# Sync-queue loop that builds the rotated field copies, and the tensor engine's look-ahead list of spread matmuls, in a three-layer CIN plus MLP kernel

A Trainium2 kernel in raw Bass, reviewed for correctness before it was run.

## The reference

~~~python
import numpy as np
import jax
import jax.numpy as jnp
def _softmax(x, axis=-1):
    return jax.nn.softmax(x, axis=axis)
def _gelu(x):
    return jax.nn.gelu(x, approximate=True)
def _silu(x):
    return jax.nn.silu(x)
def _sigmoid(x):
    return jax.nn.sigmoid(x)
def _layernorm(x, axis=-1, eps=1e-05):
    m = jnp.mean(x, axis=axis, keepdims=True)
    v = jnp.var(x, axis=axis, keepdims=True)
    return (x - m) / jnp.sqrt(v + eps)
def _scatter_add(tgt, idx, src, axis=0):
    return tgt.at[idx].add(src)
def _segment_sum(src, seg, n):
    return jax.ops.segment_sum(src, seg, n)
kernel_name = 'mk_dlrm_tower_d1_rec_r8_1a7abc'
def setup_inputs(seed: int=0):
    np.random.seed(seed)
    _w = jnp.asarray
    def _rec_inputs():
        import jax
        import jax.numpy as jnp
        _tk = jax.random.key(seed)
        dense_ctx = jax.random.normal(jax.random.fold_in(_tk, 190), (512, 16), jnp.float32)
        ids = jnp.stack([jax.random.randint(jax.random.fold_in(_tk, 200 + f), (512,), 0, v, jnp.int32) for f, v in enumerate([12500, 12500, 1250, 1250, 1000, 1000, 1250, 125000, 12500, 1250, 1250, 1000, 1250, 1250, 125000, 1000, 12500, 1250, 1250, 125000, 125000, 1250, 12500, 12500, 125000, 12500, 12500, 12500, 1250, 125000, 12500, 125000, 1000, 1000, 125000, 1250, 125000, 125000, 12500])], axis=1)
        tbl_0 = 0.05 * jax.random.normal(jax.random.fold_in(_tk, 500 + 0), (12500, 16), jnp.float32)
        tbl_1 = 0.05 * jax.random.normal(jax.random.fold_in(_tk, 500 + 1), (12500, 16), jnp.float32)
        tbl_2 = 0.05 * jax.random.normal(jax.random.fold_in(_tk, 500 + 2), (1250, 16), jnp.float32)
        tbl_3 = 0.05 * jax.random.normal(jax.random.fold_in(_tk, 500 + 3), (1250, 16), jnp.float32)
        tbl_4 = 0.05 * jax.random.normal(jax.random.fold_in(_tk, 500 + 4), (1000, 16), jnp.float32)
        tbl_5 = 0.05 * jax.random.normal(jax.random.fold_in(_tk, 500 + 5), (1000, 16), jnp.float32)
        tbl_6 = 0.05 * jax.random.normal(jax.random.fold_in(_tk, 500 + 6), (1250, 16), jnp.float32)
        tbl_7 = 0.05 * jax.random.normal(jax.random.fold_in(_tk, 500 + 7), (125000, 16), jnp.float32)
        tbl_8 = 0.05 * jax.random.normal(jax.random.fold_in(_tk, 500 + 8), (12500, 16), jnp.float32)
        tbl_9 = 0.05 * jax.random.normal(jax.random.fold_in(_tk, 500 + 9), (1250, 16), jnp.float32)
        tbl_10 = 0.05 * jax.random.normal(jax.random.fold_in(_tk, 500 + 10), (1250, 16), jnp.float32)
        tbl_11 = 0.05 * jax.random.normal(jax.random.fold_in(_tk, 500 + 11), (1000, 16), jnp.float32)
        tbl_12 = 0.05 * jax.random.normal(jax.random.fold_in(_tk, 500 + 12), (1250, 16), jnp.float32)
        tbl_13 = 0.05 * jax.random.normal(jax.random.fold_in(_tk, 500 + 13), (1250, 16), jnp.float32)
        tbl_14 = 0.05 * jax.random.normal(jax.random.fold_in(_tk, 500 + 14), (125000, 16), jnp.float32)
        tbl_15 = 0.05 * jax.random.normal(jax.random.fold_in(_tk, 500 + 15), (1000, 16), jnp.float32)
        tbl_16 = 0.05 * jax.random.normal(jax.random.fold_in(_tk, 500 + 16), (12500, 16), jnp.float32)
        tbl_17 = 0.05 * jax.random.normal(jax.random.fold_in(_tk, 500 + 17), (1250, 16), jnp.float32)
        tbl_18 = 0.05 * jax.random.normal(jax.random.fold_in(_tk, 500 + 18), (1250, 16), jnp.float32)
        tbl_19 = 0.05 * jax.random.normal(jax.random.fold_in(_tk, 500 + 19), (125000, 16), jnp.float32)
        tbl_20 = 0.05 * jax.random.normal(jax.random.fold_in(_tk, 500 + 20), (125000, 16), jnp.float32)
        tbl_21 = 0.05 * jax.random.normal(jax.random.fold_in(_tk, 500 + 21), (1250, 16), jnp.float32)
        tbl_22 = 0.05 * jax.random.normal(jax.random.fold_in(_tk, 500 + 22), (12500, 16), jnp.float32)
        tbl_23 = 0.05 * jax.random.normal(jax.random.fold_in(_tk, 500 + 23), (12500, 16), jnp.float32)
        tbl_24 = 0.05 * jax.random.normal(jax.random.fold_in(_tk, 500 + 24), (125000, 16), jnp.float32)
        tbl_25 = 0.05 * jax.random.normal(jax.random.fold_in(_tk, 500 + 25), (12500, 16), jnp.float32)
        tbl_26 = 0.05 * jax.random.normal(jax.random.fold_in(_tk, 500 + 26), (12500, 16), jnp.float32)
        tbl_27 = 0.05 * jax.random.normal(jax.random.fold_in(_tk, 500 + 27), (12500, 16), jnp.float32)
        tbl_28 = 0.05 * jax.random.normal(jax.random.fold_in(_tk, 500 + 28), (1250, 16), jnp.float32)
        tbl_29 = 0.05 * jax.random.normal(jax.random.fold_in(_tk, 500 + 29), (125000, 16), jnp.float32)
        tbl_30 = 0.05 * jax.random.normal(jax.random.fold_in(_tk, 500 + 30), (12500, 16), jnp.float32)
        tbl_31 = 0.05 * jax.random.normal(jax.random.fold_in(_tk, 500 + 31), (125000, 16), jnp.float32)
        tbl_32 = 0.05 * jax.random.normal(jax.random.fold_in(_tk, 500 + 32), (1000, 16), jnp.float32)
        tbl_33 = 0.05 * jax.random.normal(jax.random.fold_in(_tk, 500 + 33), (1000, 16), jnp.float32)
        tbl_34 = 0.05 * jax.random.normal(jax.random.fold_in(_tk, 500 + 34), (125000, 16), jnp.float32)
        tbl_35 = 0.05 * jax.random.normal(jax.random.fold_in(_tk, 500 + 35), (1250, 16), jnp.float32)
        tbl_36 = 0.05 * jax.random.normal(jax.random.fold_in(_tk, 500 + 36), (125000, 16), jnp.float32)
        tbl_37 = 0.05 * jax.random.normal(jax.random.fold_in(_tk, 500 + 37), (125000, 16), jnp.float32)
        tbl_38 = 0.05 * jax.random.normal(jax.random.fold_in(_tk, 500 + 38), (12500, 16), jnp.float32)
        _rk = jax.random.fold_in(_tk, 7)
        W_top1 = 0.05 * jax.random.normal(jax.random.fold_in(_tk, 801), (400, 512), jnp.float32)
        W_top2 = 0.0441942 * jax.random.normal(jax.random.fold_in(_tk, 802), (512, 256), jnp.float32)
        W_top3 = 0.0625 * jax.random.normal(jax.random.fold_in(_tk, 803), (256, 1), jnp.float32)
        b_top1 = jnp.zeros((512,), jnp.float32)
        b_top2 = jnp.zeros((256,), jnp.float32)
        return (dense_ctx, ids, tbl_0, tbl_1, tbl_2, tbl_3, tbl_4, tbl_5, tbl_6, tbl_7, tbl_8, tbl_9, tbl_10, tbl_11, tbl_12, tbl_13, tbl_14, tbl_15, tbl_16, tbl_17, tbl_18, tbl_19, tbl_20, tbl_21, tbl_22, tbl_23, tbl_24, tbl_25, tbl_26, tbl_27, tbl_28, tbl_29, tbl_30, tbl_31, tbl_32, tbl_33, tbl_34, tbl_35, tbl_36, tbl_37, tbl_38, W_top1, b_top1, W_top2, b_top2, W_top3)
    dense_ctx, ids, tbl_0, tbl_1, tbl_2, tbl_3, tbl_4, tbl_5, tbl_6, tbl_7, tbl_8, tbl_9, tbl_10, tbl_11, tbl_12, tbl_13, tbl_14, tbl_15, tbl_16, tbl_17, tbl_18, tbl_19, tbl_20, tbl_21, tbl_22, tbl_23, tbl_24, tbl_25, tbl_26, tbl_27, tbl_28, tbl_29, tbl_30, tbl_31, tbl_32, tbl_33, tbl_34, tbl_35, tbl_36, tbl_37, tbl_38, W_top1, b_top1, W_top2, b_top2, W_top3 = _rec_inputs()
    def _L0_rec_setup():
        import jax, jax.numpy as jnp
        import numpy as np
        B, F0, D = (512, 39, 16)
        CIN = [128, 128, 128]
        def _cin_layer(X0, Xi, W, b):
            H = W.shape[0]
            F0_, Fi = (X0.shape[1], Xi.shape[1])
            Wr = W.reshape(H, F0_, Fi)
            return jnp.einsum('hjk,bjd,bkd->bhd', Wr, X0, Xi) + b[None, :, None]
        key = jax.random.key(seed)
        ks = jax.random.split(key, 4)
        x = jax.random.normal(ks[0], (B, F0, D), dtype=jnp.float32)
        fields = [F0] + CIN
        inp = {'embedded_features': x}
        for i in range(len(CIN)):
            cin = F0 * fields[i]
            cout = fields[i + 1]
            kw = jax.random.fold_in(ks[1], i)
            inp[f'W{i}'] = jax.random.normal(kw, (cout, cin), dtype=jnp.float32) / np.sqrt(cin)
            inp[f'b{i}'] = jnp.zeros((cout,), dtype=jnp.float32)
        return inp
    _L0_rec_all = _L0_rec_setup()
    _L0_rec_in = {k: v for k, v in _L0_rec_all.items() if k in ('W0', 'b0', 'W1', 'b1', 'W2', 'b2')}
    del _L0_rec_all
    return {'dense_ctx': dense_ctx, 'ids': ids, 'tbl_0': tbl_0, 'tbl_1': tbl_1, 'tbl_2': tbl_2, 'tbl_3': tbl_3, 'tbl_4': tbl_4, 'tbl_5': tbl_5, 'tbl_6': tbl_6, 'tbl_7': tbl_7, 'tbl_8': tbl_8, 'tbl_9': tbl_9, 'tbl_10': tbl_10, 'tbl_11': tbl_11, 'tbl_12': tbl_12, 'tbl_13': tbl_13, 'tbl_14': tbl_14, 'tbl_15': tbl_15, 'tbl_16': tbl_16, 'tbl_17': tbl_17, 'tbl_18': tbl_18, 'tbl_19': tbl_19, 'tbl_20': tbl_20, 'tbl_21': tbl_21, 'tbl_22': tbl_22, 'tbl_23': tbl_23, 'tbl_24': tbl_24, 'tbl_25': tbl_25, 'tbl_26': tbl_26, 'tbl_27': tbl_27, 'tbl_28': tbl_28, 'tbl_29': tbl_29, 'tbl_30': tbl_30, 'tbl_31': tbl_31, 'tbl_32': tbl_32, 'tbl_33': tbl_33, 'tbl_34': tbl_34, 'tbl_35': tbl_35, 'tbl_36': tbl_36, 'tbl_37': tbl_37, 'tbl_38': tbl_38, 'W_top1': W_top1, 'b_top1': b_top1, 'W_top2': W_top2, 'b_top2': b_top2, 'W_top3': W_top3, 'L0_rec_W0': _L0_rec_in['W0'], 'L0_rec_b0': _L0_rec_in['b0'], 'L0_rec_W1': _L0_rec_in['W1'], 'L0_rec_b1': _L0_rec_in['b1'], 'L0_rec_W2': _L0_rec_in['W2'], 'L0_rec_b2': _L0_rec_in['b2']}
def reference(dense_ctx, ids, tbl_0, tbl_1, tbl_2, tbl_3, tbl_4, tbl_5, tbl_6, tbl_7, tbl_8, tbl_9, tbl_10, tbl_11, tbl_12, tbl_13, tbl_14, tbl_15, tbl_16, tbl_17, tbl_18, tbl_19, tbl_20, tbl_21, tbl_22, tbl_23, tbl_24, tbl_25, tbl_26, tbl_27, tbl_28, tbl_29, tbl_30, tbl_31, tbl_32, tbl_33, tbl_34, tbl_35, tbl_36, tbl_37, tbl_38, W_top1, b_top1, W_top2, b_top2, W_top3, L0_rec_W0, L0_rec_b0, L0_rec_W1, L0_rec_b1, L0_rec_W2, L0_rec_b2):
    import jax
    import jax.numpy as jnp
    def _L0_rec_ref(embedded_features, W0, b0, W1, b1, W2, b2):
        import jax, jax.numpy as jnp
        import numpy as np
        B, F0, D = (512, 39, 16)
        CIN = [128, 128, 128]
        def _cin_layer(X0, Xi, W, b):
            H = W.shape[0]
            F0_, Fi = (X0.shape[1], Xi.shape[1])
            Wr = W.reshape(H, F0_, Fi)
            return jnp.einsum('hjk,bjd,bkd->bhd', Wr, X0, Xi) + b[None, :, None]
        X0 = embedded_features
        Ws = [(W0, b0), (W1, b1), (W2, b2)]
        Xi = X0
        res = []
        for W, b in Ws:
            Xi = _cin_layer(X0, Xi, W, b)
            res.append(Xi.sum(axis=2))
        return jnp.concatenate(res, axis=1)
    e = jnp.stack([tbl_0[ids[:, 0]], tbl_1[ids[:, 1]], tbl_2[ids[:, 2]], tbl_3[ids[:, 3]], tbl_4[ids[:, 4]], tbl_5[ids[:, 5]], tbl_6[ids[:, 6]], tbl_7[ids[:, 7]], tbl_8[ids[:, 8]], tbl_9[ids[:, 9]], tbl_10[ids[:, 10]], tbl_11[ids[:, 11]], tbl_12[ids[:, 12]], tbl_13[ids[:, 13]], tbl_14[ids[:, 14]], tbl_15[ids[:, 15]], tbl_16[ids[:, 16]], tbl_17[ids[:, 17]], tbl_18[ids[:, 18]], tbl_19[ids[:, 19]], tbl_20[ids[:, 20]], tbl_21[ids[:, 21]], tbl_22[ids[:, 22]], tbl_23[ids[:, 23]], tbl_24[ids[:, 24]], tbl_25[ids[:, 25]], tbl_26[ids[:, 26]], tbl_27[ids[:, 27]], tbl_28[ids[:, 28]], tbl_29[ids[:, 29]], tbl_30[ids[:, 30]], tbl_31[ids[:, 31]], tbl_32[ids[:, 32]], tbl_33[ids[:, 33]], tbl_34[ids[:, 34]], tbl_35[ids[:, 35]], tbl_36[ids[:, 36]], tbl_37[ids[:, 37]], tbl_38[ids[:, 38]]], axis=1)
    z = _L0_rec_ref(e, L0_rec_W0, L0_rec_b0, L0_rec_W1, L0_rec_b1, L0_rec_W2, L0_rec_b2)
    z = z.reshape(z.shape[0], -1)
    h = jnp.concatenate([z, dense_ctx], axis=1)
    h = jnp.maximum(h @ W_top1 + b_top1, 0.0)
    h = jnp.maximum(h @ W_top2 + b_top2, 0.0)
    y = h @ W_top3
    return y
_drawn_inputs = setup_inputs
def setup_inputs(seed=0):
    import zlib
    import numpy as np
    out = dict(_drawn_inputs(seed))
    spreads = {'b_top1': (0.0, 0.1),
     'b_top2': (0.0, 0.1),
     'L0_rec_b0': (0.0, 0.1),
     'L0_rec_b1': (0.0, 0.1),
     'L0_rec_b2': (0.0, 0.1)}
    factors = {'tbl_0': 8.0,
     'tbl_1': 6.044,
     'tbl_2': 5.394,
     'tbl_3': 6.985,
     'tbl_4': 8.0,
     'tbl_5': 8.0,
     'tbl_6': 8.0,
     'tbl_7': 6.726,
     'tbl_8': 8.0,
     'tbl_9': 8.0,
     'tbl_10': 8.0,
     'tbl_11': 7.367,
     'tbl_12': 8.0,
     'tbl_13': 8.0,
     'tbl_14': 4.554,
     'tbl_15': 5.588,
     'tbl_16': 8.0,
     'tbl_17': 8.0,
     'tbl_18': 8.0,
     'tbl_19': 5.905,
     'tbl_20': 7.37,
     'tbl_21': 8.0,
     'tbl_22': 8.0,
     'tbl_23': 8.0,
     'tbl_24': 8.0,
     'tbl_25': 7.112,
     'tbl_26': 6.147,
     'tbl_27': 8.0,
     'tbl_28': 8.0,
     'tbl_29': 8.0,
     'tbl_30': 6.398,
     'tbl_31': 6.661,
     'tbl_32': 8.0,
     'tbl_33': 6.108,
     'tbl_34': 8.0,
     'tbl_35': 7.383,
     'tbl_36': 8.0,
     'tbl_37': 6.614,
     'tbl_38': 8.0,
     'L0_rec_W0': 3.207}
    for name, (base, spread) in spreads.items():
        noise = np.random.default_rng([zlib.crc32(name.encode()), seed]).standard_normal(out[name].shape)
        drawn = base * np.exp(spread * noise) if base else spread * noise
        out[name] = jnp.asarray(drawn.astype(out[name].dtype))
    for name, factor in factors.items():
        out[name] = (out[name] * factor).astype(out[name].dtype)
    return out
~~~

## The kernel before

This version deadlocked:

~~~text
DeadlockException: Deadlock detected!
simulate(): machine quiescent with 29 timeline(s) still parked — deadlock:
  core 0 I-2353: parked on DeviceAcquire { device: Engine { engine: PE, component: WAIT_STAGE }, role: OTHER, parts: DeviceParts { mask: 65535, mode: 0 } }
  core 0 I-2353: parked on SemWait { wait: SyncWait { sync_type: semaphore, id: 130, ant_name: Some("prod_ready"), wait_mode: sem_ge_imm, wait_value: Some(735), wait_reg: None }, receive_overhead_ns: 29 }
  core 0 I-2355: parked on DeviceAcquire { device: Engine { engine: PE, component: WAIT_STAGE }, role: OTHER, parts: DeviceParts { mask: 65535, mode: 0 } }
  core 0 I-2356: parked on DeviceAcquire { device: Engine { engine: PE, component: WAIT_STAGE }, role: OTHER, parts: DeviceParts { mask: 65535, mode: 0 } }
  core 0 I-2357: parked on DeviceAcquire { device: Engine { engine: PE, component: WAIT_STAGE }, role: OTHER, parts: DeviceParts { mask: 65535, mode: 0 } }
  core 0 I-2358: parked on DeviceAcquire { device: Engine { engine: PE, component: WAIT_STAGE }, role: OTHER, parts: DeviceParts { mask: 65535, mode: 0 } }
  core 0 I-2359: parked on DeviceAcquire { device: Engine { engine: PE, component: WAIT_STAGE }, role: OTHER, parts: DeviceParts { mask: 65535, mode: 0 } }
  core 0 I-2361: parked on DeviceAcquire { device: Engine { engine: PE, component: WAIT_STAGE }, role: OTHER, parts: DeviceParts { mask: 65535, mode: 0 } }
[cut]
~~~

~~~python
from contextlib import ExitStack
import numpy as np
import concourse.bass as bass
from concourse import mybir
F32 = mybir.dt.float32
BF16 = mybir.dt.bfloat16
I32 = mybir.dt.int32
U32 = mybir.dt.uint32
ALU = mybir.AluOpType
ACT = mybir.ActivationFunctionType
AX = mybir.AxisListType
P = 128
B, F, D, H = 512, 39, 16, 128
PARTS = 3
FI, FO = 4, -(-F // 4)
FP = FI * FO
KX = PARTS * FP
CB = P // FI
COLS = CB * D
CHUNKS = B // CB
GB = 8
GROUPS = CB // GB
R0 = F + 1
K0 = 3 * R0
T0 = (F // 2 + 1 + 2) // 3
ROTW = P + F - 1
HID1, HID2, DENSE = 512, 256, 16
XRING = 4
C_ROT, C_SEL, C_FI, C_B, C_MASK = 0, ROTW, ROTW + K0, ROTW + K0 + FI, ROTW + K0 + FI + CB
C_ID = C_MASK + GB
C_ALL = C_ID + P
L0_AFTER = (3, 8, 13, 18, 23, 28, 33)
STEPS_NEXT = []
for _s in range(F):
    STEPS_NEXT.append((1, _s))
    if _s in L0_AFTER:
        STEPS_NEXT.append((0, L0_AFTER.index(_s)))
STEPS_LAST = [(1, s) for s in range(F)]
PE_SHIFTS = (1, 20, 37)
DMA_SHIFTS = [s for s in range(1, F) if s not in PE_SHIFTS]
RING = 7
NSTEP = len(STEPS_NEXT)
SPREADS = sum(not layer or k in PE_SHIFTS for layer, k in STEPS_NEXT)
assert NSTEP % 2 == 0 and SPREADS % 2 == 0 and len(DMA_SHIFTS) % RING == 0
TURN_AFTER, CYC_AFTER, LAY_AFTER, G_AFTER = 2, 5, 12, (10, 15, 21, 26)
def first_step(c):
    return T0 + NSTEP * c
def is_spread(layer, k):
    return not layer or k in PE_SHIFTS
def first_spread(c):
    return T0 + SPREADS * c
def wait_done(engine, semaphore, count):
    if not (isinstance(count, int) and count <= 0):
        engine.wait_ge(semaphore, count)
def build(nc, a):
    ctx = ExitStack()
    with ctx:
        def sb(name, shape, dt=F32):
            return ctx.enter_context(nc.sbuf_tensor(name, shape, dt))
        def ps(name, shape=(P, 512), dt=F32):
            return ctx.enter_context(nc.psum_tensor(name, list(shape), dt))
        def sem(name):
            return ctx.enter_context(nc.semaphore(name))
        const = sb("const", [P, C_ALL])
        rot = sb("rot", [KX, ROTW], BF16)
        sel = sb("sel", [KX, K0], BF16)
        pick = sb("pick", [P, CB], BF16)
        rows = sb("rows", [P, CHUNKS, FO], I32)
        first_row = sb("first_row", [P, FO], I32)
        emb = sb("emb", [P, 2, FO * D])
        rest = sb("rest", [P, FO * D])
        narrow = sb("narrow", [P, D, PARTS, FO], BF16)
        parts = sb("parts", [P, 2, D, KX], BF16)
        xs = sb("xs", [KX, XRING, COLS], BF16)
        x0cyc = sb("x0cyc", [P, 2, COLS])
        turned = sb("turned", [P, RING, COLS])
        w0 = sb("w0", [K0, T0, H])
        w1 = sb("w1", [P, F, H])
        w2 = sb("w2", [P, F, H])
        x0a = sb("x0a", [K0, COLS])
        x1 = sb("x1", [P, 2, COLS])
        x2 = sb("x2", [P, COLS])
        x2t = sb("x2t", [P, GROUPS, H])
        diag = sb("diag", [P, GROUPS, GB, F])
        prod = sb("prod", [P, 2, COLS])
        gram = sb("gram", [P, F, B])
        z = sb("z", [P, 3, B])
        wt1 = sb("wt1", [P, 3, HID1])
        wt1d = sb("wt1d", [DENSE, HID1])
        dense = sb("dense", [DENSE, B])
        wt2 = sb("wt2", [P, HID1 // P, HID2])
        wt3 = sb("wt3", [P, HID2 // P])
        bias = sb("bias", [P, 3])
        bias2d = sb("bias2d", [P, 1])
        bt1 = sb("bt1", [P, HID1 // P])
        bt2 = sb("bt2", [P, HID2 // P])
        y = sb("y", [1, B])
        w0ab = sb("w0ab", [K0, 2, T0 * H])
        h1, h2 = turned[:, 0:4, :], turned[:, 4:6, :]
        spread = [ps("spread0"), ps("spread1")]
        acc0, acc1 = ps("acc0"), ps("acc1")
        misc0, misc1 = ps("misc0"), ps("misc1")
        gps = [ps("gps0"), ps("gps1")]
        ids_in, const_in, w0_in, w1_in, w2_in = (sem(n) for n in ("ids_in", "const_in", "w0_in", "w1_in", "w2_in"))
        bias_in, mlp_in, out_done = sem("bias_in"), sem("mlp_in"), sem("out_done")
        gathered = [sem(f"gathered{i}") for i in range(2)]
        turned_in = [sem(f"turned_in{i}") for i in range(RING)]
        bias2d_ready = sem("bias2d_ready")
        const_ready = sem("const_ready")
        w0_ready = sem("w0_ready")
        rows_ready = sem("rows_ready")
        split_step = sem("split_step")
        parts_ready = sem("parts_ready")
        lay_done, xs_ready = sem("lay_done"), sem("xs_ready")
        cyc_done, cyc_ready = sem("cyc_done"), sem("cyc_ready")
        base_done, x0a_ready = sem("base_done"), sem("x0a_ready")
        spread_ready = sem("spread_ready")
        prod_ready = sem("prod_ready")
        main_done = sem("main_done")
        x1_ready, x2_ready = sem("x1_ready"), sem("x2_ready")
        x0t_done, diag_ready = sem("x0t_done"), sem("diag_ready")
        x2t_done, x2t_ready = sem("x2t_done"), sem("x2t_ready")
        g_done, g_ready = sem("g_done"), sem("g_ready")
        z_sums = sem("z_sums")
        tail_mm, tail_act = sem("tail_mm"), sem("tail_act")
        def chunk_cols(c):
            return xs[:, bass.ds(c & (XRING - 1), 1), :].rearrange("p c n -> p (c n)")
        def ring(buf, c):
            return buf[:, bass.ds(c & 1, 1), :].rearrange("p c n -> p (c n)")
        block = ctx.enter_context(nc.Block())
        @block.sync
        def _(sp):
            sp.dma_start(rows[:, :, :], a["ids"]).then_inc(ids_in, 16)
            sp.dma_start(first_row[:, :], a["first_row"]).then_inc(ids_in, 16)
            sp.dma_start(const[:, :], a["const"]).then_inc(const_in, 16)
            sp.dma_start(w0ab[:, :, :], a["w0ab"]).then_inc(w0_in, 16)
            for i in range(3):
                sp.dma_start(bias[:, i:i + 1], a[f"b{i}"].rearrange("(p o) -> p o", o=1)).then_inc(bias_in, 16)
            sp.dma_start(w1[:, :, :], a["w1"]).then_inc(w1_in, 16)
            def free_slot(c, i, steps):
                if i >= RING:
                    return first_step(c) + steps.index((1, DMA_SHIFTS[i - RING])) + 1
                if isinstance(c, int) and c == 0:
                    return 0
                return first_step(c - 1) + STEPS_NEXT.index((1, DMA_SHIFTS[i - RING])) + 1
            def turn_chunk(c, steps):
                at, ready, free = (c & 1) * COLS, c + 1, free_slot(c, 0, steps)
                if not isinstance(c, int):
                    at, ready, free = sp.snap(at), sp.snap(ready), sp.snap(free)
                src = x0cyc[:, :, :].rearrange("p c n -> p (c n)")[:, bass.ds(at, COLS)]
                sp.wait_ge(cyc_ready, ready)
                for i, s in enumerate(DMA_SHIFTS):
                    slot = i % RING
                    wait_done(sp, prod_ready, free_slot(c, i, steps) if i else free)
                    n = (P - s) // 16 * 16
                    again = (n + s) % F
                    sp.dma_start(turned[0:n, slot, :], src[s:s + n, :]).then_inc(turned_in[slot], 16)
                    sp.dma_start(turned[n:P, slot, :], src[again:again + P - n, :]).then_inc(turned_in[slot], 16)
            turn_chunk(0, STEPS_NEXT)
            sp.dma_start(w2[:, :, :], a["w2"]).then_inc(w2_in, 16)
            sp.dma_start(wt1[:, :, :], a["W_top1"][0:3 * H, :].rearrange("(i p) n -> p i n", p=P)).then_inc(mlp_in, 16)
            sp.dma_start(wt1d[:, :], a["W_top1"][3 * H:, :]).then_inc(mlp_in, 16)
            sp.dma_start(dense[:, :], a["dense_t"]).then_inc(mlp_in, 16)
            sp.dma_start(wt2[:, :, :], a["W_top2"].rearrange("(i p) n -> p i n", p=P)).then_inc(mlp_in, 16)
            sp.dma_start(wt3[:, :], a["w_top3"]).then_inc(mlp_in, 16)
            sp.dma_start(bt1[:, :], a["b_top1"]).then_inc(mlp_in, 16)
            sp.dma_start(bt2[:, :], a["b_top2"]).then_inc(mlp_in, 16)
            with sp.Fori(1, CHUNKS - 1) as c:
                turn_chunk(c, STEPS_NEXT)
            turn_chunk(CHUNKS - 1, STEPS_LAST)
            sp.wait_ge(tail_act, 8)
            sp.dma_start(a["out"].rearrange("b o -> o b"), y[:, :]).then_inc(out_done, 16)
            sp.wait_ge(out_done, 16)
        @block.gpsimd
        def _(pool):
            def gather(c, buf):
                for fo in range(FO):
                    pool.indirect_dma_start(
                        emb[:, buf, fo * D:(fo + 1) * D], None, a["tables"],
                        bass.IndirectOffsetOnAxis(ap=rows[:, c, fo:fo + 1].bitcast(U32), axis=0),
                    ).then_inc(gathered[buf], 16)
            def split(c, buf):
                pool.wait_ge(gathered[buf], 16 * FO * (c // 2 + 1))
                e = emb[:, buf, :].rearrange("p (f d) -> p d f", d=D)
                left = rest[:, :].rearrange("p (d f) -> p d f", d=D)
                if c:
                    pool.wait_ge(parts_ready, c)
                pool.tensor_copy(narrow[:, :, 0, :], e).then_inc(split_step, 1)
                pool.wait_ge(split_step, 4 * c + 1)
                pool.tensor_tensor(left, e, narrow[:, :, 0, :], ALU.subtract).then_inc(split_step, 1)
                pool.wait_ge(split_step, 4 * c + 2)
                pool.tensor_copy(narrow[:, :, 1, :], left).then_inc(split_step, 1)
                pool.wait_ge(split_step, 4 * c + 3)
                pool.tensor_tensor(narrow[:, :, 2, :], left, narrow[:, :, 1, :], ALU.subtract).then_inc(split_step, 1)
                pool.wait_ge(split_step, 4 * c + 4)
                if c >= 2:
                    pool.wait_ge(lay_done, c - 1)
                n = D * PARTS * FO
                wide = narrow[:, :, :, :].rearrange("p d a (f o) -> p (d a f) o", o=1).to_broadcast([P, n, FI])
                mask = const[:, C_FI:C_FI + FI].rearrange("p (o f) -> p o f", o=1).to_broadcast([P, n, FI])
                pool.tensor_tensor(parts[:, buf].rearrange("p d (m f) -> p (d m) f", f=FI), wide, mask,
                                   ALU.mult).then_inc(parts_ready, 1)
            pool.wait_ge(ids_in, 2 * 16)
            base = first_row[:, :].rearrange("p (o f) -> p o f", o=1).to_broadcast([P, CHUNKS, FO])
            pool.tensor_tensor(rows[:, :, :], rows[:, :, :], base, ALU.add).then_inc(rows_ready, 1)
            pool.wait_ge(rows_ready, 1)
            gather(0, 0)
            pool.wait_ge(const_in, 16)
            for c in range(CHUNKS):
                if c + 1 < CHUNKS:
                    if c:
                        pool.wait_ge(split_step, 4 * c)
                    gather(c + 1, (c + 1) % 2)
                split(c, c % 2)
        @block.tensor
        def _(pe):
            def lay_out(c):
                pe.wait_ge(parts_ready, c + 1)
                split = parts[:, bass.ds(c & 1, 1), :, :].rearrange("p c d k -> p (c d k)")
                for d in range(D):
                    mm = pe.matmul(misc1[0:KX, d * CB:(d + 1) * CB], split[:, d * KX:(d + 1) * KX], pick[:, :],
                                   start=True, stop=True)
                mm.then_inc(lay_done, 1)
            def cyclic(c):
                pe.matmul(misc1[:, :], rot[:, 0:P], chunk_cols(c), start=True, stop=True).then_inc(cyc_done, 1)
            def base(c):
                pe.matmul(misc0[0:K0, :], sel[:, :], chunk_cols(c), start=True, stop=True).then_inc(base_done, 1)
            def spread_x0(layer, k, c, buf):
                m, shift = (P, k) if layer else (K0, 3 * k)
                pe.matmul(spread[buf][0:m, :], rot[:, shift:shift + m], chunk_cols(c),
                          start=True, stop=True).then_inc(spread_ready, 1)
            def contract(layer, k, buf):
                if layer:
                    mm = pe.matmul(acc1[:, :], w1[:, k, :], prod[:, buf, :], start=(k == 0), stop=(k == F - 1))
                else:
                    mm = pe.matmul(acc0[:, :], w0[:, k, :], prod[0:K0, buf, :], start=(k == 0), stop=(k == T0 - 1))
                mm.then_inc(main_done, 1)
            def x0_turned(c):
                v = chunk_cols(c).rearrange("p (g n) -> p g n", g=GROUPS)
                for g in range(GROUPS):
                    mm = pe.matmul(misc1[:, g * F:(g + 1) * F], v[:, g], rot[:, 0:F], start=True, stop=True)
                mm.then_inc(x0t_done, 1)
            def x2_turned(c):
                v = x2[:, :].rearrange("p (g n) -> p g n", g=GROUPS)
                for g in range(GROUPS):
                    mm = pe.transpose(misc0[:, g * H:(g + 1) * H], v[:, g], const[:, C_ID:C_ID + P])
                mm.then_inc(x2t_done, 1)
            def gram_group(c, g):
                if g == 0:
                    pe.wait_ge(x2t_ready, c + 1)
                    pe.wait_ge(diag_ready, c + 1)
                wait_done(pe, g_ready, GROUPS * c if g < 2 else GROUPS * c + g - 1)
                pe.matmul(gps[g % 2][:, 0:GB * F], x2t[:, g, :],
                          diag[:, g, :, :].rearrange("p b j -> p (b j)"), start=True, stop=True).then_inc(g_done, 1)
            def chunk(c, prev, nxt, lay):
                steps = STEPS_NEXT if nxt else STEPS_LAST
                n0, b0 = first_step(c), T0 % 2
                spreads = [(1 - layer, layer, k) for layer, k in steps if is_spread(layer, k)]
                if nxt:
                    spreads += [(1, 1, PE_SHIFTS[0]), (2, 0, 0)][:2 if lay else 1]
                if nxt:
                    if prev:
                        wait_done(pe, x2t_ready, c - 1)
                    base(c + 1)
                if prev:
                    if nxt:
                        pe.wait_ge(xs_ready, c + 2)
                    x0_turned(c - 1)
                for i, (layer, k) in enumerate(steps):
                    pe.wait_ge(prod_ready, n0 + i + 1)
                    if is_spread(layer, k):
                        at = sum(is_spread(*st) for st in steps[:i])
                        if at + 2 < len(spreads):
                            ahead, l2, k2 = spreads[at + 2]
                            if (ahead, l2) == (2, 0):
                                pe.wait_ge(xs_ready, c + 3)
                            spread_x0(l2, k2, c + ahead, (b0 + at) % 2)
                    if layer and k == 0 and prev:
                        pe.wait_ge(x2_ready, c)
                    if not layer and k == 0:
                        pe.wait_ge(x1_ready, c + 1)
                    contract(layer, k, (T0 + i) % 2)
                    if not layer:
                        continue
                    if prev and k == TURN_AFTER:
                        if nxt:
                            pe.wait_ge(x0a_ready, c + 2)
                        x2_turned(c - 1)
                    if nxt and k == CYC_AFTER:
                        if prev:
                            pe.wait_ge(diag_ready, c)
                        cyclic(c + 1)
                    if lay and k == LAY_AFTER:
                        pe.wait_ge(cyc_ready, c + 2)
                        lay_out(c + 2)
                    if prev and k in G_AFTER:
                        gram_group(c - 1, G_AFTER.index(k))
            pe.wait_ge(const_ready, 3)
            lay_out(0)
            pe.wait_ge(xs_ready, 1)
            base(0)
            cyclic(0)
            steps = [(0, k) for k in range(T0)] + [(1, PE_SHIFTS[0])]
            for i in range(2):
                spread_x0(*steps[i], 0, i)
            pe.wait_ge(w0_ready, 1)
            for i in range(T0):
                pe.wait_ge(prod_ready, i + 1)
                if i + 2 < len(steps):
                    spread_x0(*steps[i + 2], 0, i % 2)
                contract(0, i, i % 2)
            pe.wait_ge(cyc_ready, 1)
            lay_out(1)
            pe.wait_ge(xs_ready, 2)
            spread_x0(0, 0, 1, (T0 + 1) % 2)
            pe.wait_ge(w1_in, 16)
            chunk(0, False, True, True)
            chunk(1, True, True, True)
            with pe.Fori(2, CHUNKS - 2) as c:
                chunk(c, True, True, True)
            chunk(CHUNKS - 2, True, True, False)
            chunk(CHUNKS - 1, True, False, False)
            x0_turned(CHUNKS - 1)
            pe.wait_ge(x2_ready, CHUNKS)
            x2_turned(CHUNKS - 1)
            for g in range(GROUPS):
                gram_group(CHUNKS - 1, g)
            pe.wait_ge(w2_in, 16)
            pe.wait_ge(g_ready, GROUPS * CHUNKS)
            for j in range(F):
                mm = pe.matmul(acc1[:, :], w2[:, j, :], gram[:, j, :], start=(j == 0), stop=(j == F - 1))
            mm.then_inc(tail_mm, 1)
            pe.wait_ge(mlp_in, 7 * 16)
            pe.wait_ge(z_sums, 2 * CHUNKS)
            pe.wait_ge(diag_ready, CHUNKS)
            hid = [acc0, misc0, misc1, gps[0]]
            for m in range(HID1 // P):
                cols = slice(m * P, (m + 1) * P)
                pe.matmul(hid[m][:, :], wt1[:, 0, cols], z[:, 0, :], start=True, stop=False)
                pe.matmul(hid[m][:, :], wt1[:, 1, cols], z[:, 1, :], start=False, stop=False)
                pe.matmul(hid[m][:, :], wt1d[:, cols], dense[:, :], start=False, stop=False)
            pe.wait_ge(tail_act, 1)
            for m in range(HID1 // P):
                cols = slice(m * P, (m + 1) * P)
                pe.matmul(hid[m][:, :], wt1[:, 2, cols], z[:, 2, :], start=False, stop=True).then_inc(tail_mm, 1)
            hid2 = [gps[1], spread[0]]
            for i in range(HID1 // P):
                pe.wait_ge(tail_act, 2 + i)
                for m in range(HID2 // P):
                    mm = pe.matmul(hid2[m][:, :], wt2[:, i, m * P:(m + 1) * P], h1[:, i, :],
                                   start=(i == 0), stop=(i == HID1 // P - 1))
                    if i == HID1 // P - 1:
                        mm.then_inc(tail_mm, 1)
            for i in range(HID2 // P):
                pe.wait_ge(tail_act, 6 + i)
                mm = pe.matmul(spread[1][0:1, :], wt3[:, i:i + 1], h2[:, i, :],
                               start=(i == 0), stop=(i == HID2 // P - 1))
            mm.then_inc(tail_mm, 1)
        @block.vector
        def _(dve):
            def product(c, steps, i):
                layer, k = steps[i]
                n, buf = first_step(c) + i, (T0 + i) % 2
                m = P if layer else K0
                other = ring(x1, c) if layer else x0a[:, :]
                if is_spread(layer, k):
                    at = sum(is_spread(*st) for st in steps[:i])
                    dve.wait_ge(spread_ready, first_spread(c) + at + 1)
                    field = spread[(T0 + at) % 2][0:m, :]
                elif k == 0:
                    dve.wait_ge(cyc_ready, c + 1)
                    field = ring(x0cyc, c)
                else:
                    at = DMA_SHIFTS.index(k)
                    uses = c * (len(DMA_SHIFTS) // RING) + at // RING
                    dve.wait_ge(turned_in[at % RING], 2 * 16 * (uses + 1))
                    field = turned[:, at % RING, :]
                dve.wait_ge(main_done, n - 1)
                dve.tensor_tensor(prod[0:m, buf, :], field, other, ALU.mult).then_inc(prod_ready, 1)
            def sum_dims(layer, c, src):
                dve.tensor_reduce(z[:, layer, bass.ds(c * CB, CB)].rearrange("p (g b) -> p g b", g=GROUPS),
                                  src.rearrange("p (g d b) -> p g b d", g=GROUPS, d=D), AX.X, ALU.add).then_inc(z_sums, 1)
            def block_diagonal(c):
                dve.wait_ge(x0t_done, c + 1)
                wait_done(dve, g_done, GROUPS * c)
                x0t = misc1[:, 0:GROUPS * F].rearrange("p (g o j) -> p g o j", g=GROUPS, o=1)
                mask = const[:, C_MASK:C_MASK + GB].rearrange("p (g b o) -> p g b o", g=1, o=1)
                dve.tensor_tensor(diag[:, :, :, :], x0t.to_broadcast([P, GROUPS, GB, F]),
                                  mask.to_broadcast([P, GROUPS, GB, F]), ALU.mult).then_inc(diag_ready, 1)
            def chunk(c, prev, nxt):
                steps = STEPS_NEXT if nxt else STEPS_LAST
                for i, (layer, k) in enumerate(steps):
                    if layer and k == 0:
                        dve.wait_ge(x1_ready, c + 1)
                    if not layer and k == 0:
                        dve.wait_ge(x0a_ready, c + 2)
                    product(c, steps, i)
                    if layer and k == 0 and prev:
                        block_diagonal(c - 1)
                    if layer and k == 1 and prev:
                        dve.wait_ge(x2_ready, c)
                        sum_dims(1, c - 1, x2[:, :])
                    if layer and k == 5:
                        sum_dims(0, c, ring(x1, c))
            dve.wait_ge(w0_in, 16)
            dve.tensor_tensor(w0[:, :, :].rearrange("p s h -> p (s h)"), w0ab[:, 0], w0ab[:, 1],
                              ALU.add).then_inc(w0_ready, 1)
            dve.wait_ge(const_in, 16)
            dve.wait_ge(x0a_ready, 1)
            for i in range(T0):
                dve.wait_ge(spread_ready, i + 1)
                if i >= 2:
                    dve.wait_ge(main_done, i - 1)
                dve.tensor_tensor(prod[0:K0, i % 2, :], spread[i % 2][0:K0, :], x0a[:, :],
                                  ALU.mult).then_inc(prod_ready, 1)
            chunk(0, False, True)
            chunk(1, True, True)
            with dve.Fori(2, CHUNKS - 1) as c:
                chunk(c, True, True)
            chunk(CHUNKS - 1, True, False)
            block_diagonal(CHUNKS - 1)
            dve.wait_ge(x2_ready, CHUNKS)
            sum_dims(1, CHUNKS - 1, x2[:, :])
        @block.scalar
        def _(act):
            def evacuate_layout(c):
                act.wait_ge(lay_done, c + 1)
                act.activation(chunk_cols(c).rearrange("p (g d b) -> p g d b", g=GROUPS, d=D),
                               misc1[0:KX, :].rearrange("p (d g b) -> p g d b", d=D, b=GB),
                               ACT.Copy).then_inc(xs_ready, 1)
            def evacuate_cyclic(c):
                act.wait_ge(cyc_done, c + 1)
                act.activation(ring(x0cyc, c), misc1[:, :], ACT.Copy).then_inc(cyc_ready, 1)
            def evacuate_base(c):
                act.wait_ge(base_done, c + 1)
                act.activation(x0a[:, :], misc0[0:K0, :], ACT.Copy).then_inc(x0a_ready, 1)
            def evacuate_x1(c, steps_done):
                act.wait_ge(main_done, steps_done)
                act.activation(ring(x1, c), acc0[:, :], ACT.Identity,
                               bias=bias[:, 0:1]).then_inc(x1_ready, 1)
            def evacuate_x2(c):
                act.wait_ge(main_done, first_step(c + 1) if not isinstance(c, int) or c < CHUNKS - 1
                            else first_step(c) + len(STEPS_LAST))
                wait_done(act, x2t_done, c)
                wait_done(act, z_sums, 2 * c)
                act.activation(x2[:, :], acc1[:, :], ACT.Identity, bias=bias[:, 1:2]).then_inc(x2_ready, 1)
            def evacuate_turned(c):
                act.wait_ge(x2t_done, c + 1)
                act.activation(x2t[:, :, :].rearrange("p g h -> p (g h)"), misc0[:, :],
                               ACT.Copy).then_inc(x2t_ready, 1)
            def evacuate_gram(c, g):
                act.wait_ge(g_done, GROUPS * c + g + 1)
                act.activation(gram[:, :, bass.ds(c * CB + g * GB, GB)],
                               gps[g % 2][:, 0:GB * F].rearrange("p (b j) -> p j b", b=GB),
                               ACT.Copy).then_inc(g_ready, 1)
            def chunk(c, prev, nxt, lay):
                if prev:
                    evacuate_x2(c - 1)
                if nxt:
                    evacuate_base(c + 1)
                if prev:
                    evacuate_turned(c - 1)
                if nxt:
                    evacuate_cyclic(c + 1)
                for g in range(GROUPS):
                    if prev:
                        evacuate_gram(c - 1, g)
                    if g == 0 and lay:
                        evacuate_layout(c + 2)
                if nxt:
                    last_l0 = max(i for i, (layer, _) in enumerate(STEPS_NEXT) if not layer)
                    evacuate_x1(c + 1, first_step(c) + last_l0 + 1)
            act.wait_ge(const_in, 16)
            act.activation(rot[:, :], const[0:KX, C_ROT:C_ROT + ROTW], ACT.Copy).then_inc(const_ready, 1)
            act.activation(sel[:, :], const[0:KX, C_SEL:C_SEL + K0], ACT.Copy).then_inc(const_ready, 1)
            act.activation(pick[:, :], const[:, C_B:C_B + CB], ACT.Copy).then_inc(const_ready, 1)
            act.wait_ge(bias_in, 3 * 16)
            act.mul(bias2d[:, :], bias[:, 2:3], float(D)).then_inc(bias2d_ready, 1)
            evacuate_layout(0)
            evacuate_base(0)
            evacuate_cyclic(0)
            evacuate_x1(0, T0)
            evacuate_layout(1)
            chunk(0, False, True, True)
            chunk(1, True, True, True)
            with act.Fori(2, CHUNKS - 2) as c:
                chunk(c, True, True, True)
            chunk(CHUNKS - 2, True, True, False)
            chunk(CHUNKS - 1, True, False, False)
            evacuate_x2(CHUNKS - 1)
            evacuate_turned(CHUNKS - 1)
            for g in range(GROUPS):
                evacuate_gram(CHUNKS - 1, g)
            act.wait_ge(tail_mm, 1)
            act.wait_ge(bias2d_ready, 1)
            act.activation(z[:, 2, :], acc1[:, :], ACT.Identity, bias=bias2d[:, 0:1]).then_inc(tail_act, 1)
            act.wait_ge(mlp_in, 7 * 16)
            for m, src in enumerate([acc0, misc0, misc1, gps[0]]):
                act.wait_ge(tail_mm, 2 + m)
                act.activation(h1[:, m, :], src[:, :], ACT.Relu, bias=bt1[:, m:m + 1]).then_inc(tail_act, 1)
            for m, src in enumerate([gps[1], spread[0]]):
                act.wait_ge(tail_mm, 6 + m)
                act.activation(h2[:, m, :], src[:, :], ACT.Relu, bias=bt2[:, m:m + 1]).then_inc(tail_act, 1)
            act.wait_ge(tail_mm, 8)
            act.activation(y[:, :], spread[1][0:1, :], ACT.Copy).then_inc(tail_act, 1)
def constants():
    pack = np.zeros((P, C_ALL), np.float32)
    for row in range(KX):
        j = row % FP
        if j < F:
            pack[row, C_ROT + j:C_ROT + ROTW:F] = 1.0
            pack[row, C_SEL + j:C_SEL + K0:R0] = 1.0
    for row in range(P):
        pack[row, C_FI + row // CB] = 1.0
        pack[row, C_B + row % CB] = 1.0
        pack[row, C_MASK + row % GB] = 1.0
        pack[row, C_ID + row] = 1.0
    return pack
def layer0_layout(w):
    w = w.reshape(H, F, F)
    pair = np.zeros((K0, 2, T0, H), np.float32)
    i = np.arange(F)
    for tile in range(T0):
        for u in range(3):
            shift = 3 * tile + u
            if shift > F // 2:
                continue
            pair[R0 * u:R0 * u + F, 0, tile] = w[:, i, (i + shift) % F].T
            if shift:
                pair[R0 * u:R0 * u + F, 1, tile] = w[:, (i + shift) % F, i].T
    return pair.reshape(K0, 2, T0 * H)
def kernel(**inputs):
    import concourse.bacc as bacc
    from concourse.bass_utils import run_bass_kernel_spmd
    def host(name):
        return np.ascontiguousarray(np.asarray(inputs[name]))
    k = np.arange(P)
    w1 = host("L0_rec_W1").reshape(H, F, H)
    tables = [host(f"tbl_{f}") for f in range(F)]
    starts = np.cumsum([0] + [len(t) for t in tables])
    field = np.minimum(np.arange(FP), F - 1).reshape(FO, FI)
    arrays = {
        "tables": np.concatenate(tables),
        "ids": host("ids").reshape(CHUNKS, CB, F)[:, :, field].transpose(3, 1, 0, 2).reshape(P, CHUNKS, FO),
        "first_row": np.repeat(starts[field.T].astype(np.int32), CB, axis=0),
        "const": constants(),
        "w0ab": layer0_layout(host("L0_rec_W0")),
        "w1": np.stack([w1[:, (k + s) % F, k].T for s in range(F)], axis=1),
        "w2": host("L0_rec_W2").reshape(H, F, H).transpose(2, 1, 0),
        "b0": host("L0_rec_b0"), "b1": host("L0_rec_b1"), "b2": host("L0_rec_b2"),
        "W_top1": host("W_top1"), "W_top2": host("W_top2"),
        "dense_t": host("dense_ctx").T,
        "w_top3": host("W_top3").reshape(HID2 // P, P).T,
        "b_top1": host("b_top1").reshape(HID1 // P, P).T,
        "b_top2": host("b_top2").reshape(HID2 // P, P).T,
    }
    nc = bacc.Bacc("TRN2", target_bir_lowering=False, num_devices=1)
    aps = {}
    for name in arrays:
        arrays[name] = np.ascontiguousarray(arrays[name])
        aps[name] = nc.dram_tensor(f"in_{name}", arrays[name].shape, mybir.dt.from_np(arrays[name].dtype),
                                   kind="ExternalInput").ap()
    aps["out"] = nc.dram_tensor("out_y", (B, 1), F32, kind="ExternalOutput").ap()
    build(nc, aps)
    r = run_bass_kernel_spmd(nc, [{f"in_{n}": v for n, v in arrays.items()}], core_ids=[0])
    return r.results[0]["out_y"]
~~~

## The change

The kernel runs 16 chunks of 32 samples. Most rotated copies of the field matrix are made by SBUF-to-SBUF DMAs, and a few by "spread" matmuls issued two uses ahead. The revision makes the look-ahead list of the second-last chunk also supply the last chunk's second spread (shift 20), so that every product finds its operand. It also walks the DMA loop two chunks per trip, so that the `x0cyc` source buffer is a build-time constant and only one wait value is put in a register beforehand.

~~~diff
--- before.py
+++ after.py
@@ -142,33 +142,34 @@
                     return first_step(c) + steps.index((1, DMA_SHIFTS[i - RING])) + 1
                 if isinstance(c, int) and c == 0:
                     return 0
                 return first_step(c - 1) + STEPS_NEXT.index((1, DMA_SHIFTS[i - RING])) + 1
-            def turn_chunk(c, steps):
-                at, ready, free = (c & 1) * COLS, c + 1, free_slot(c, 0, steps)
+            def turn_chunk(c, buf, steps):
+                src = x0cyc[:, buf, :]
+                free = free_slot(c, 0, steps)
                 if not isinstance(c, int):
-                    at, ready, free = sp.snap(at), sp.snap(ready), sp.snap(free)
-                src = x0cyc[:, :, :].rearrange("p c n -> p (c n)")[:, bass.ds(at, COLS)]
-                sp.wait_ge(cyc_ready, ready)
+                    free = sp.to_reg(free)
+                sp.wait_ge(cyc_ready, c + 1)
                 for i, s in enumerate(DMA_SHIFTS):
                     slot = i % RING
                     wait_done(sp, prod_ready, free_slot(c, i, steps) if i else free)
                     n = (P - s) // 16 * 16
                     again = (n + s) % F
                     sp.dma_start(turned[0:n, slot, :], src[s:s + n, :]).then_inc(turned_in[slot], 16)
                     sp.dma_start(turned[n:P, slot, :], src[again:again + P - n, :]).then_inc(turned_in[slot], 16)
-            turn_chunk(0, STEPS_NEXT)
+            turn_chunk(0, 0, STEPS_NEXT)
             sp.dma_start(w2[:, :, :], a["w2"]).then_inc(w2_in, 16)
             sp.dma_start(wt1[:, :, :], a["W_top1"][0:3 * H, :].rearrange("(i p) n -> p i n", p=P)).then_inc(mlp_in, 16)
             sp.dma_start(wt1d[:, :], a["W_top1"][3 * H:, :]).then_inc(mlp_in, 16)
             sp.dma_start(dense[:, :], a["dense_t"]).then_inc(mlp_in, 16)
             sp.dma_start(wt2[:, :, :], a["W_top2"].rearrange("(i p) n -> p i n", p=P)).then_inc(mlp_in, 16)
             sp.dma_start(wt3[:, :], a["w_top3"]).then_inc(mlp_in, 16)
             sp.dma_start(bt1[:, :], a["b_top1"]).then_inc(mlp_in, 16)
             sp.dma_start(bt2[:, :], a["b_top2"]).then_inc(mlp_in, 16)
-            with sp.Fori(1, CHUNKS - 1) as c:
-                turn_chunk(c, STEPS_NEXT)
-            turn_chunk(CHUNKS - 1, STEPS_LAST)
+            with sp.Fori(1, CHUNKS - 1, 2) as c:
+                turn_chunk(c, 1, STEPS_NEXT)
+                turn_chunk(c + 1, 0, STEPS_NEXT)
+            turn_chunk(CHUNKS - 1, 1, STEPS_LAST)
             sp.wait_ge(tail_act, 8)
             sp.dma_start(a["out"].rearrange("b o -> o b"), y[:, :]).then_inc(out_done, 16)
             sp.wait_ge(out_done, 16)
         @block.gpsimd
@@ -256,9 +257,9 @@
                 steps = STEPS_NEXT if nxt else STEPS_LAST
                 n0, b0 = first_step(c), T0 % 2
                 spreads = [(1 - layer, layer, k) for layer, k in steps if is_spread(layer, k)]
                 if nxt:
-                    spreads += [(1, 1, PE_SHIFTS[0]), (2, 0, 0)][:2 if lay else 1]
+                    spreads += [(1, 1, PE_SHIFTS[0]), (2, 0, 0) if lay else (1, 1, PE_SHIFTS[1])]
                 if nxt:
                     if prev:
                         wait_done(pe, x2t_ready, c - 1)
                     base(c + 1)
~~~

## The check

The check is the build for the chip, then a run in the instruction-level simulator with its race detector on. The run must end, and the outputs must be finite and agree with the reference within bounds. The ways it can end:

A. it passes
B. a data race: two accesses to the same memory (SBUF, PSUM or DRAM) that nothing orders, a PSUM bank conflict among them
C. a semaphore race: a wait that different increments can meet, or an increment or clear that is not ordered with a wait and can change what the wait sees
D. deadlock or hang: instructions wait on each other for ever, whether the build finds the cycle, the simulator stops, or the run times out
E. NaN or inf turns up in an output or on the way
F. wrong values: finite, but they differ from the reference by more than the check allows
G. a read of memory that was never written or still holds another tile's data, or an access out of bounds
H. the build refuses the kernel: no space, an operand or instruction that the hardware rules do not allow, or a check of the builder such as low-precision accumulation
I. the chip stops the program with an error

## The review, before the run

**Spread counts (the old hang).** PE stopped at `prod_ready` 735. That equals 7 + 46·15 + 37 + 1, the shift-37 step of chunk 15. The old list for chunk 14 had 11 entries, so `at`=9 issued nothing and shift 20 of chunk 15 was never produced.

The list now has 12 entries. At `at`=8, shift 1 of chunk 15 goes to buffer (7+8)%2=1. At `at`=9, shift 20 goes to buffer 0. In chunk 15, `at`=0 issues `spreads[2]`, shift 37, into buffer 1.

DVE reads `spread[(T0 + at) % 2]`, which gives buffers 1, 0, 1 for shifts 1, 20, 37, so they match. Increments are 9 before chunk 0, 10 in each of 15 chunks and 1 in chunk 15, or 160. The last wait is 157+2+1=160.

The new entry reads `chunk_cols(15)`, and chunk 13 already waited for `xs_ready` 16. Each overwrite of a spread bank follows `pe.wait_ge(prod_ready, n0 + i + 1)` for the product that read it. Chunks with `lay` true keep the same list.

**Sync loop.** `sp.Fori(1, CHUNKS - 1, 2)` gives c=1,3,…,13. Each trip handles c with buffer 1 and c+1 with buffer 0. Chunk 0 uses buffer 0 and chunk 15 buffer 1, so all 16 chunks run once and parity agrees with `ring(x0cyc, c)`.

- Slot reuse: 35 shifts over 7 slots gives five uses per chunk. Use i waits for the product of shift i−7, or of entry 28+i in the previous chunk. For c+1 this becomes `first_step(c)`, which is right.
- Completion: each use adds 2·16 to `turned_in[slot]`. DVE waits for 32·(uses+1), the full count that "DMA: Bandwidth & Descriptors" in the Trainium skill requires. The next pair is issued only after that product, so increments of two uses cannot mix.
- `x0cyc` reuse: DMA reads of chunk c reach `turned_in`, then DVE, `prod_ready`, PE `cyclic(c+2)`, `cyc_done` and the ACT overwrite.
- Rows: `again = (n + s) % F` keeps the cyclic index, and the largest row read is below 128.

**Least trusted line.** `free = sp.to_reg(free)` replaces a snapped value. It is computed inside the loop body and used once, after the expression wait on `cyc_ready`. If that register were recycled, slot 0 could be overwritten early. The variable is held across the use, and the other waits already lower similar expressions, so this looks sound.

**PSUM banks.** Eight tensors occupy eight banks.
- `misc1`: `cyclic` waits for `diag_ready`, `lay_out` for `cyc_ready`, `x0_turned` for `xs_ready`. In chunk 15 that last wait is absent, but PE already saw `g_ready` from ACT evacuations issued after `evacuate_cyclic(15)`.
- `misc0`: `x2t_ready` and `x0a_ready` alternate correctly.
- `acc0` waits for `x1_ready`, `acc1` for `x2_ready`, and `gps` for `g_ready`.

**Tail, which the old run never reached.** `main_done` ends at 7+690+39=736, exactly the wait in `evacuate_x2(15)`. `z_sums` ends at 32, `diag_ready` and `x2t_ready` at 16, `g_ready` at 64. `tail_mm` runs 1, 2–5, 6–7, 8, and `tail_act` runs 1, 2–5, 6–7, 8; every wait has its increment. `h1` and `h2` reuse `turned` only after `z_sums` 32, hence after every product. Hidden-layer banks are distinct from those ACT is reading.

**Uninitialised reads.** Layer-0 tiles use 120 rows throughout; the padded field duplicates row 38 and meets zero weights. The `gps` reads in `evacuate_gram` cover only the 312 written columns.

**Layouts and numerics.** Layer-0 pairs cover shifts 0–19 once, with shift 20 zeroed; `w1`, `w2` and the 16·b2 bias agree with the einsums. X0 is split into three bf16 parts and summed in fp32; the rest is fp32.

**Space.** Allocations are unchanged at about 204 KiB per partition, and the previous version built.

Chances: A 0.80, B 0.06, C 0.01, D 0.04, E 0.01, F 0.03, G 0.01, H 0.04, I 0.00.
Forecast: A.

## The result

The version passed the check.

## Why

**The old hang fixes the main point.** With T0 = 7, NSTEP = 46 and SPREADS = 10, chunk 15 starts at step 7 + 46·15 = 697. The tensor engine was parked on `prod_ready` at `wait_value: Some(735)`, which is step 37 of chunk 15, the shift-37 step.

In code order, the vector engine's `dve.wait_ge(spread_ready, first_spread(c) + at + 1)` stands before the multiply that raises `prod_ready` to 735. For shift 37 it asks for 157 + 2 + 1 = 160.

The tensor engine could raise `spread_ready` only at points before its wait for 735. It issued 9 before chunk 0, 10 in each of chunks 0 to 13, 9 in chunk 14 and 1 in chunk 15, which is 159. The tensor engine waits for the product, the product waits for a 160th spread, and no instruction issues one.

The missing spread was chunk 15's shift 20. Its own product did not hang: its wait for 159 was met by the shift-37 spread. By the code it then read `spread[0]`, which still held chunk 14's shift 37. The old run stopped before its output could be checked.

**Why the list now holds.** Chunk 14's list has 12 entries, so the guard `if at + 2 < len(spreads):` lets all ten of its spread steps issue, and the total is 160. The new entry goes to bank (1 + 9) % 2 = 0, where the vector engine reads shift 20, `spread[(T0 + at) % 2]` with `at` = 1. Before that write, `pe.wait_ge(prod_ready, n0 + i + 1)` waits for the product that last read bank 0. Its source, `chunk_cols(15)`, is complete because chunk 13 waited for `xs_ready` 16.

Listing shift 20 before shift 1 would keep the counts right and swap the operands, giving wrong values (not run).

**The DMA loop.** `sp.Fori(1, CHUNKS - 1, 2)` takes c = 1, 3, …, 13 and handles c with buffer 1 and c + 1 with buffer 0. With chunk 0 outside on buffer 0 and chunk 15 on buffer 1, each chunk runs once. The parity matches the scalar engine's `ring(x0cyc, c)`. Exchanged buffers would read another chunk's field matrix (not run).

The 35 shifts fill 7 slots five times per chunk. A slot is refilled only after `wait_done(sp, prod_ready, ...)` sees the product that used it. The reader waits for `2 * 16 * (uses + 1)`, the full count of both DMAs. That is what the skill page "DMA: Bandwidth & Descriptors" requires of a semaphore that several engines raise.

`x0cyc` is overwritten for chunk c + 2 only after `cyclic(c + 2)`. The tensor engine issues it late enough that every product of chunk c, and so every DMA feeding one, has finished.

**The bank with a missing wait.** In chunk 15 `x0_turned` writes `misc1` without waiting for `xs_ready`. During chunk 14 the tensor engine's `g_ready` waits in `gram_group` already required scalar-engine work issued after `evacuate_cyclic(15)`.

**What is not settled.** The two edits were not run apart. The old DMA loop had met the vector engine's waits through shift 36 of chunk 15, since `prod_ready` reached 734, so that rewrite was not needed to clear this hang. Whether the old loop would have passed the race detector and value check with only the list fixed is not run.

## On a chip

No run on a chip is shown. The waits follow the full-count rule for DMA semaphores and the bank-ordering rule of the skill page "PSUM — Partial Sum Buffer", but that rests on those pages and the code. Real DMA completion timing, fp32 rounding on the engines and speed stay open.

## The review in hindsight

The forecast was right. The deciding step was turning 735 into "7 + 46·15 + 37 + 1" and counting spread increments to 160 against the last wait, with the bank of each late spread checked as well as its count. The loop was then closed by parity and by five uses per slot. The tail, which the old run never reached, was also counted to its end.

One gap is real but small. The review says shift 20 was never produced while the hang sits at shift 37, and does not explain the distance. The shift-37 spread supplied the 159th increment, so shift 20's wait passed on another spread's count and its product read a stale bank. That shows why the bank check mattered as much as the total.

The line named as least trusted, `free = sp.to_reg(free)`, did no harm in the run. The doubt was stated with a modest weight and did not sway the forecast.

## What to carry to other kernels

When a producer issues work ahead of its use, count its increments through every special-cased first and last trip and compare the total with the consumer's last wait. A counting semaphore does not say which item arrived: a skipped item can be covered by the next one's increment, so the hang can show at a later item and an operand before it can be stale. When a loop is rewritten to two items per trip, check the trip list, the buffer parity against the other engines and the items left outside the loop.
